# Four-layer GATv2 kernel in raw Bass: when DVE takes the linear score columns during the first layer's node phase

A Trainium2 kernel in raw Bass, reviewed for correctness before it was run.

## The reference

~~~python
import numpy as np
import jax
import jax.numpy as jnp
def _softmax(x, axis=-1):
    return jax.nn.softmax(x, axis=axis)
def _gelu(x):
    return jax.nn.gelu(x, approximate=True)
def _silu(x):
    return jax.nn.silu(x)
def _sigmoid(x):
    return jax.nn.sigmoid(x)
def _layernorm(x, axis=-1, eps=1e-05):
    m = jnp.mean(x, axis=axis, keepdims=True)
    v = jnp.var(x, axis=axis, keepdims=True)
    return (x - m) / jnp.sqrt(v + eps)
def _scatter_add(tgt, idx, src, axis=0):
    return tgt.at[idx].add(src)
def _segment_sum(src, seg, n):
    return jax.ops.segment_sum(src, seg, n)
kernel_name = 'mk_gnn_resnorm_d1_gnn_r32_0fb87e'
def setup_inputs(seed: int=0):
    np.random.seed(seed)
    _w = jnp.asarray
    def _rec_inputs():
        import jax
        import jax.numpy as jnp
        _gk = jax.random.key(seed)
        x = -0.0008691 + 1 * jax.random.normal(jax.random.fold_in(_gk, 1), (3125, 64), jnp.float32)
        _s = jax.random.randint(jax.random.fold_in(_gk, 2), (50000,), 0, 3125, jnp.int32)
        _d = jax.random.randint(jax.random.fold_in(_gk, 3), (50000,), 0, 3125, jnp.int32)
        _loop = jnp.arange(3125, dtype=jnp.int32)
        src = jnp.concatenate([_s, _d, _loop])
        dst = jnp.concatenate([_d, _s, _loop])
        _o = jnp.argsort(dst, stable=True)
        src = src[_o]
        dst = dst[_o]
        return (x, src, dst)
    x, src, dst = _rec_inputs()
    def _L0_gnn_setup():
        import jax, jax.numpy as jnp
        import numpy as np
        N = 625
        E = 10000
        F = 64
        H = 4
        G = 32
        EPS = 1e-05
        def _gatv2(x, src, dst, Wl, bl, Wr, br, att, bias):
            n = x.shape[0]
            h, c = att.shape
            xl = (x @ Wl + bl).reshape(n, h, c)
            xr = (x @ Wr + br).reshape(n, h, c)
            e = jax.nn.leaky_relu(xl[src] + xr[dst], 0.2)
            s = jnp.einsum('ehc,hc->eh', e, att)
            m = jax.ops.segment_max(s, dst, num_segments=n)
            a = jnp.exp(s - m[dst])
            alpha = a / jax.ops.segment_sum(a, dst, num_segments=n)[dst]
            out = jax.ops.segment_sum(alpha[:, :, None] * xl[src], dst, num_segments=n)
            return out.reshape(n, h * c) + bias
        key = jax.random.key(seed)
        ks = jax.random.split(key, 20)
        d = {}
        d['x'] = jax.random.normal(ks[0], (N, F), jnp.float32)
        d['edge_index'] = jax.random.randint(ks[1], (2, E), 0, N)
        d['batch'] = jnp.sort(jax.random.randint(ks[2], (N,), 0, G))
        layer_cfg = [('l0', F, H), ('l1', F * H, H), ('l2', F * H, H), ('l3', F * H, 1)]
        i = 3
        for name, ic, h in layer_cfg:
            kk = jax.random.split(ks[i], 3)
            i += 1
            scale = 1.0 / np.sqrt(ic)
            d[name + '_Wl'] = jax.random.normal(kk[0], (ic, h * F), jnp.float32) * scale
            d[name + '_bl'] = jnp.zeros((h * F,), jnp.float32)
            d[name + '_Wr'] = jax.random.normal(kk[1], (ic, h * F), jnp.float32) * scale
            d[name + '_br'] = jnp.zeros((h * F,), jnp.float32)
            d[name + '_att'] = jax.random.normal(kk[2], (h, F), jnp.float32) * (1.0 / np.sqrt(F))
            d[name + '_bias'] = jnp.zeros((h * F,), jnp.float32)
        d['ln_w'] = jnp.ones((F,), jnp.float32)
        d['ln_b'] = jnp.zeros((F,), jnp.float32)
        return d
    _L0_gnn_all = _L0_gnn_setup()
    _L0_gnn_in = {k: v for k, v in _L0_gnn_all.items() if k in ('l0_Wl', 'l0_bl', 'l0_Wr', 'l0_br', 'l0_att', 'l0_bias', 'l1_Wl', 'l1_bl', 'l1_Wr', 'l1_br', 'l1_att', 'l1_bias', 'l2_Wl', 'l2_bl', 'l2_Wr', 'l2_br', 'l2_att', 'l2_bias', 'l3_Wl', 'l3_bl', 'l3_Wr', 'l3_br', 'l3_att', 'l3_bias', 'ln_w', 'ln_b')}
    del _L0_gnn_all
    return {'x': x, 'src': src, 'dst': dst, 'L0_gnn_l0_Wl': _L0_gnn_in['l0_Wl'], 'L0_gnn_l0_bl': _L0_gnn_in['l0_bl'], 'L0_gnn_l0_Wr': _L0_gnn_in['l0_Wr'], 'L0_gnn_l0_br': _L0_gnn_in['l0_br'], 'L0_gnn_l0_att': _L0_gnn_in['l0_att'], 'L0_gnn_l0_bias': _L0_gnn_in['l0_bias'], 'L0_gnn_l1_Wl': _L0_gnn_in['l1_Wl'], 'L0_gnn_l1_bl': _L0_gnn_in['l1_bl'], 'L0_gnn_l1_Wr': _L0_gnn_in['l1_Wr'], 'L0_gnn_l1_br': _L0_gnn_in['l1_br'], 'L0_gnn_l1_att': _L0_gnn_in['l1_att'], 'L0_gnn_l1_bias': _L0_gnn_in['l1_bias'], 'L0_gnn_l2_Wl': _L0_gnn_in['l2_Wl'], 'L0_gnn_l2_bl': _L0_gnn_in['l2_bl'], 'L0_gnn_l2_Wr': _L0_gnn_in['l2_Wr'], 'L0_gnn_l2_br': _L0_gnn_in['l2_br'], 'L0_gnn_l2_att': _L0_gnn_in['l2_att'], 'L0_gnn_l2_bias': _L0_gnn_in['l2_bias'], 'L0_gnn_l3_Wl': _L0_gnn_in['l3_Wl'], 'L0_gnn_l3_bl': _L0_gnn_in['l3_bl'], 'L0_gnn_l3_Wr': _L0_gnn_in['l3_Wr'], 'L0_gnn_l3_br': _L0_gnn_in['l3_br'], 'L0_gnn_l3_att': _L0_gnn_in['l3_att'], 'L0_gnn_l3_bias': _L0_gnn_in['l3_bias'], 'L0_gnn_ln_w': _L0_gnn_in['ln_w'], 'L0_gnn_ln_b': _L0_gnn_in['ln_b']}
def reference(x, src, dst, L0_gnn_l0_Wl, L0_gnn_l0_bl, L0_gnn_l0_Wr, L0_gnn_l0_br, L0_gnn_l0_att, L0_gnn_l0_bias, L0_gnn_l1_Wl, L0_gnn_l1_bl, L0_gnn_l1_Wr, L0_gnn_l1_br, L0_gnn_l1_att, L0_gnn_l1_bias, L0_gnn_l2_Wl, L0_gnn_l2_bl, L0_gnn_l2_Wr, L0_gnn_l2_br, L0_gnn_l2_att, L0_gnn_l2_bias, L0_gnn_l3_Wl, L0_gnn_l3_bl, L0_gnn_l3_Wr, L0_gnn_l3_br, L0_gnn_l3_att, L0_gnn_l3_bias, L0_gnn_ln_w, L0_gnn_ln_b):
    import jax
    import jax.numpy as jnp
    def _L0_gnn_ref(x, edge_index, batch, l0_Wl, l0_bl, l0_Wr, l0_br, l0_att, l0_bias, l1_Wl, l1_bl, l1_Wr, l1_br, l1_att, l1_bias, l2_Wl, l2_bl, l2_Wr, l2_br, l2_att, l2_bias, l3_Wl, l3_bl, l3_Wr, l3_br, l3_att, l3_bias, ln_w, ln_b):
        import jax, jax.numpy as jnp
        import numpy as np
        N = 625
        E = 10000
        F = 64
        H = 4
        G = 32
        EPS = 1e-05
        def _gatv2(x, src, dst, Wl, bl, Wr, br, att, bias):
            n = x.shape[0]
            h, c = att.shape
            xl = (x @ Wl + bl).reshape(n, h, c)
            xr = (x @ Wr + br).reshape(n, h, c)
            e = jax.nn.leaky_relu(xl[src] + xr[dst], 0.2)
            s = jnp.einsum('ehc,hc->eh', e, att)
            m = jax.ops.segment_max(s, dst, num_segments=n)
            a = jnp.exp(s - m[dst])
            alpha = a / jax.ops.segment_sum(a, dst, num_segments=n)[dst]
            out = jax.ops.segment_sum(alpha[:, :, None] * xl[src], dst, num_segments=n)
            return out.reshape(n, h * c) + bias
        n = x.shape[0]
        loop = jnp.arange(n)
        src = jnp.concatenate([edge_index[0], loop])
        dst = jnp.concatenate([edge_index[1], loop])
        lrelu = lambda t: jax.nn.leaky_relu(t, 0.01)
        h = lrelu(_gatv2(x, src, dst, l0_Wl, l0_bl, l0_Wr, l0_br, l0_att, l0_bias))
        h = lrelu(_gatv2(h, src, dst, l1_Wl, l1_bl, l1_Wr, l1_br, l1_att, l1_bias))
        h = lrelu(_gatv2(h, src, dst, l2_Wl, l2_bl, l2_Wr, l2_br, l2_att, l2_bias))
        h = lrelu(_gatv2(h, src, dst, l3_Wl, l3_bl, l3_Wr, l3_br, l3_att, l3_bias)) + x
        cnt = jax.ops.segment_sum(jnp.ones((n,), h.dtype), batch, num_segments=G) * h.shape[1]
        mean = jax.ops.segment_sum(h.sum(-1), batch, num_segments=G) / cnt
        hc = h - mean[batch][:, None]
        var = jax.ops.segment_sum((hc * hc).sum(-1), batch, num_segments=G) / cnt
        return hc / jnp.sqrt(var + EPS)[batch][:, None] * ln_w + ln_b
    edge_index = jnp.stack([src, dst])
    batch0 = jnp.zeros((3125,), jnp.int32)
    x = _layernorm(x + _L0_gnn_ref(x, edge_index, batch0, L0_gnn_l0_Wl, L0_gnn_l0_bl, L0_gnn_l0_Wr, L0_gnn_l0_br, L0_gnn_l0_att, L0_gnn_l0_bias, L0_gnn_l1_Wl, L0_gnn_l1_bl, L0_gnn_l1_Wr, L0_gnn_l1_br, L0_gnn_l1_att, L0_gnn_l1_bias, L0_gnn_l2_Wl, L0_gnn_l2_bl, L0_gnn_l2_Wr, L0_gnn_l2_br, L0_gnn_l2_att, L0_gnn_l2_bias, L0_gnn_l3_Wl, L0_gnn_l3_bl, L0_gnn_l3_Wr, L0_gnn_l3_br, L0_gnn_l3_att, L0_gnn_l3_bias, L0_gnn_ln_w, L0_gnn_ln_b), axis=-1)
    return x
_drawn_inputs = setup_inputs
def setup_inputs(seed=0):
    import zlib
    import numpy as np
    out = dict(_drawn_inputs(seed))
    spreads = {'L0_gnn_l0_bl': (0.0, 0.8),
     'L0_gnn_l0_br': (0.0, 0.8),
     'L0_gnn_l0_bias': (0.0, 0.8),
     'L0_gnn_l1_bl': (0.0, 0.506),
     'L0_gnn_l1_br': (0.0, 0.8),
     'L0_gnn_l1_bias': (0.0, 0.525),
     'L0_gnn_l2_bl': (0.0, 0.338),
     'L0_gnn_l2_br': (0.0, 0.8),
     'L0_gnn_l2_bias': (0.0, 0.415),
     'L0_gnn_l3_bl': (0.0, 0.8),
     'L0_gnn_l3_br': (0.0, 0.8),
     'L0_gnn_l3_bias': (0.0, 0.8),
     'L0_gnn_ln_w': (1.0, 0.2),
     'L0_gnn_ln_b': (0.0, 0.1)}
    factors = {'L0_gnn_l0_Wl': 8.0,
     'L0_gnn_l0_Wr': 8.0,
     'L0_gnn_l0_att': 6.821,
     'L0_gnn_l1_Wl': 3.473,
     'L0_gnn_l1_Wr': 8.0,
     'L0_gnn_l1_att': 8.0,
     'L0_gnn_l2_Wr': 8.0,
     'L0_gnn_l2_att': 8.0,
     'L0_gnn_l3_Wr': 8.0,
     'L0_gnn_l3_att': 8.0}
    for name, (base, spread) in spreads.items():
        noise = np.random.default_rng([zlib.crc32(name.encode()), seed]).standard_normal(out[name].shape)
        drawn = base * np.exp(spread * noise) if base else spread * noise
        out[name] = jnp.asarray(drawn.astype(out[name].dtype))
    for name, factor in factors.items():
        out[name] = (out[name] * factor).astype(out[name].dtype)
    return out
~~~

## The kernel before

This version deadlocked:

~~~text
DeadlockException: Deadlock detected!
simulate(): machine quiescent with 25 timeline(s) still parked — deadlock:
  core 0 I-1171: parked on SemWait { wait: SyncWait { sync_type: semaphore, id: 141, ant_name: Some("q_taken"), wait_mode: sem_ge_imm, wait_value: Some(1), wait_reg: None }, receive_overhead_ns: 35 }
  core 0 I-1173: parked on DeviceAcquire { device: Engine { engine: Pool, component: WAIT_STAGE }, role: OTHER, parts: DeviceParts { mask: 65535, mode: 0 } }
  core 0 I-1174: parked on DeviceAcquire { device: Engine { engine: Pool, component: WAIT_STAGE }, role: OTHER, parts: DeviceParts { mask: 65535, mode: 0 } }
  core 0 I-1176: parked on DeviceAcquire { device: Engine { engine: Pool, component: WAIT_STAGE }, role: OTHER, parts: DeviceParts { mask: 65535, mode: 0 } }
  core 0 I-128830: parked on SemWait { wait: SyncWait { sync_type: semaphore, id: 142, ant_name: Some("third"), wait_mode: sem_ge_imm, wait_value: Some(2), wait_reg: None }, receive_overhead_ns: 7 }
  core 0 I-128831: parked on DeviceAcquire { device: Engine { engine: DVE, component: WAIT_STAGE }, role: OTHER, parts: DeviceParts { mask: 65535, mode: 0 } }
  core 0 I-128832: parked on DeviceAcquire { device: Engine { engine: DVE, component: WAIT_STAGE }, role: OTHER, parts: DeviceParts { mask: 65535, mode: 0 } }
  core 0 I-128834: parked on DeviceAcquire { device: Engine { engine: DVE, component: WAIT_STAGE }, role: OTHER, parts: DeviceParts { mask: 65535, mode: 0 } }
[cut]
~~~

Parts that the change does not touch are left out, as marked.

~~~python
from contextlib import ExitStack
import concourse.bass as bass
from concourse import mybir
F32 = mybir.dt.float32
BF16 = mybir.dt.bfloat16
I32 = mybir.dt.int32
U8 = mybir.dt.uint8
ALU = mybir.AluOpType
ACT = mybir.ActivationFunctionType
AX = mybir.AxisListType
P = 128
CT = 32
GT = 4
NG = CT // GT
HMAX = 4
LAG = NG + 5
PACE = 2 * CT + 1
BIG = 2.0 ** 100
SLOPE_ATT = 0.2
SLOPE_OUT = 0.01
EPS = 1e-5
PARTS = 3
MG = 13
MS = 7
SV = 20
SP_ = 3
SA = 4
DST0 = 4
SRC0 = 12
TURN0 = 15
LIST0 = 15
LATE0 = 7
def ceil_div(a, b):
    return -(-a // b)
def lin(c, a, b):
    i, k = c
    return a * k + b if i is None else i * (2 * a) + (a * k + b)
def shift(c, d):
    return (c[0], c[1] + d)
def program(nc, x, src, dst, layers, ln_w, ln_b, out):
    N, F = x.shape
    E = src.shape[0]
    NB = ceil_div(N, P)
    OT = ceil_div(E, P)
    NC = ceil_div(OT + NB - 1, CT)
    NC += NC % 2
    NT = NC * CT
    TG = ceil_div(NT, P)
    NL = len(layers)
    HS = [lay["att"].shape[0] for lay in layers]
    FS = [h * F for h in HS]
    FP = [max(f, P) for f in FS]
    WR = [FP[l] + HMAX for l in range(NL)]
    WS = [FS[l] + 2 * HS[l] for l in range(NL)]
    KI = [F] + FS[:-1]
    KC = [ceil_div(k, P) for k in KI]
    KP = [min(k, P) for k in KI]
    WROW, WSUM, FMAX = max(WR), max(WS), max(FS)
    AREA = NB * WROW
    EDIV = max(d for d in range(1, P + 1) if E % d == 0)
    EROW = E // EDIV
    LASTN = N - (NB - 1) * P
    NPAD = (OT + 1) * P - E
    W_DMAS = [0]
    for l in range(NL):
        W_DMAS.append(W_DMAS[-1] + 16 * (2 * KC[l] + HS[l]))
    W_DMAS = W_DMAS[1:]
    V_DMAS = 16 * 3
    NK = [f // P for f in FP]
    UNITS_BEFORE = [sum(NC * NG * NK[m] for m in range(l)) for l in range(NL)]
    STARTS = [NB * q // MG for q in range(MG + 1)]
    SELF = [NB * q // MS for q in range(MS + 1)]
    group_of = [q for q in range(MG) for _ in range(STARTS[q], STARTS[q + 1])]
    with ExitStack() as ctx:
        def sb(name, shape, dt=F32):
            return ctx.enter_context(nc.sbuf_tensor(name, shape, dt))
        def sem(name):
            return ctx.enter_context(nc.semaphore(name))
        def dram(name, shape, dt=F32):
            return nc.dram_tensor(name, shape, dt, kind="Internal").ap()
        dst_d = dram("dst_padded", (OT + 1, P), I32)
        src_d = dram("src_padded", (OT + 1, P), I32)
        loc_d = dram("loc_rows", (NT + 2 * GT, P), BF16)
        key_d = dram("key_rows", ((TG * P + 2) * P,))
        blk_d = dram("block_of_tile", (TG * P,), I32)
        table = [dram(f"table{l}", (NB * P, WR[l])) for l in range(NL)]
        ring = sb("ring", [P, 2 * CT * WROW])
        acc = sb("acc", [P, NB, WSUM])
        xr_parts = [[sb(f"xr_part{r}_{q}", [P, NB, P], BF16) for q in range(FMAX // P)] for r in range(PARTS)]
        s_self = sb("s_self", [P, NB, HMAX])
        ident = sb("ident", [P, P])
        iota_row = sb("iota_row", [P, P])
        iota_col = sb("iota_col", [P, 1])
        tile_no = sb("tile_no", [P, TG])
        block_edge = sb("block_edge", [P, NB - 1])
        ones = sb("ones", [P, P])
        fpad = sb("fpad", [1, P])
        loc_e = sb("loc_e", [P, TG * P])
        src_e = sb("src_e", [P, TG * P], I32)
        block_row = sb("block_row", [1, NT + 1], I32)
        block_bytes = sb("block_bytes", [1, NT], U8)
        pen_f = sb("pen_f", [P, NC, P], BF16)
        pen_b = sb("pen_b", [P, NC, P], BF16)
        chunk_cont = sb("chunk_cont", [1, NC])
        row_pen_f = sb("row_pen_f", [1, NC, CT], BF16)
        row_pen_b = sb("row_pen_b", [1, NC, CT], BF16)
        heads_pen_f = sb("heads_pen_f", [1, HMAX, CT + 1])
        heads_pen_b = sb("heads_pen_b", [1, HMAX, CT])
        carry_pen_f = sb("carry_pen_f", [1, NC, CT], BF16)
        carry_pen_b = sb("carry_pen_b", [1, NC, CT], BF16)
        locbc = sb("locbc", [P, 2, 2 * GT * P], BF16)
        oht = sb("oht", [P, 2, 2 * GT * P], BF16)
        oh = sb("oh", [P, 2, GT, P])
        relu_z = sb("relu_z", [P, 2, GT, 2, P])
        weighted = sb("weighted", [P, 2, GT, WSUM])
        score = sb("score", [P, P])
        run_fwd = sb("run_fwd", [P, P])
        run_bwd = sb("run_bwd", [P, P])
        edge_max = sb("edge_max", [P, P])
        shifted = sb("shifted", [P, P])
        max_last = sb("max_last", [P, P])
        prob_t = sb("prob_t", [P, P])
        prob_e = sb("prob_e", [P, 2, CT, HMAX])
        max_e = sb("max_e", [P, 2, CT, HMAX])
        run_in = sb("run_in", [1, HMAX, CT + 1])
        run_row = sb("run_row", [1, HMAX, CT + 1])
        back_row = sb("back_row", [1, HMAX, CT])
        linear = sb("linear", [P, P])
        carry_b = sb("carry_b", [1, HMAX, CT])
        boundary = sb("boundary", [1, 2, HMAX])
        first_hot = sb("first_hot", [1, P])
        carry_col = sb("carry_col", [P, 2 + HMAX])
        rescale = sb("rescale", [P, HMAX])
        bias_out = sb("bias_out", [P, FMAX])
        att_hi = sb("att_hi", [P, FMAX])
        att_lo = sb("att_lo", [P, FMAX])
        att_cols = sb("att_cols", [P, 2, 2 * CT - HMAX])
        node_mask = sb("node_mask", [P, NB])
        bias_part = sb("bias_part", [PARTS, 2, 2 * FMAX], BF16)
        bias_rows = sb("bias_rows", [PARTS, 2 * FMAX], BF16)
        ones_rows = sb("ones_rows", [PARTS, P], BF16)
        part_from = sb("part_from", [PARTS, PARTS])
        lnw = sb("lnw", [P, 2, F])
        tiny = sb("tiny", [P, 8])
        ps_z = ctx.enter_context(nc.psum_tensor("ps_z", [P, 3, 512], F32))
        ps_p = ctx.enter_context(nc.psum_tensor("ps_p", [P, 512], F32))
        ps_s = ctx.enter_context(nc.psum_tensor("ps_s", [P, 512], F32))
        ps_m = ctx.enter_context(nc.psum_tensor("ps_m", [P, 512], F32))
        ps_o = ctx.enter_context(nc.psum_tensor("ps_o", [P, 2, 512], F32))
        WIN = NC * (P + 2)
        SPARE = 2 * AREA + P
        assert SPARE + 4 * FMAX + 8 * NB * HMAX + 2 * (NT + 1) <= 2 * CT * WROW and AREA + NB * P + WIN <= SPARE
        spare = ring[:, SPARE:]
        weights = spare[:, 0:4 * FMAX].rearrange("p (k f) -> p k f", k=2)
        small = spare[:, 4 * FMAX:4 * FMAX + 8 * NB * HMAX].rearrange("p (k n) -> p k n", k=8)
        pads = weighted[0:1, 0, :, :].rearrange("o t f -> o (t f)")[:, 0:2 * NPAD].bitcast(I32).rearrange("o (k e) -> o k e", k=2)
        tmp = relu_z[:, :, :, :, :].rearrange("p a t k e -> p (a t k e)").rearrange("p (k f) -> p k f", f=FMAX)
        assert AREA + 4 * FMAX <= CT * WR[0] and max(WR) == WR[0] and (NC - 1) % 2 == 1
        bias_in, bias_rest = (ring[0:PARTS, AREA + k * 2 * FMAX:AREA + (k + 1) * 2 * FMAX] for k in range(2))
        PM_L, PM_F, PM_C, PM_B = P, 2 * P, 3 * P, 3 * P + 2
        PP_PROB, PP_MAX, PP_IOTA, PP_MERGE = 0, P, 2 * P, 3 * P
        dst_in = sem("dst_in")
        padded = sem("padded")
        const_ready = sem("const_ready")
        pool_own = sem("pool_own")
        dve_own = sem("dve_own")
        counts_ready = sem("counts_ready")
        counts_sum = sem("counts_sum")
        runs_ready = sem("runs_ready")
        rows_in = sem("rows_in")
        keys_ready = sem("keys_ready")
        prep_turned = sem("prep_turned")
        stored = sem("stored")
        keys_in = sem("keys_in")
        ends_ready = sem("ends_ready")
        ends_sum = sem("ends_sum")
        edge_rows = sem("edge_rows")
        edge_rows_in = sem("edge_rows_in")
        src_rows_in = sem("src_rows_in")
        key_ready = sem("key_ready")
        key_stored = sem("key_stored")
        blk_stored = sem("blk_stored")
        lists_ready = sem("lists_ready")
        pens_copied = sem("pens_copied")
        pens_ready = sem("pens_ready")
        x_room = sem("x_room")
        x_in = sem("x_in")
        att_room = sem("att_room")
        att_scaled = sem("att_scaled")
        vectors_in = sem("vectors_in")
        weights_in = sem("weights_in")
        att_ready = sem("att_ready")
        biases_ready = sem("biases_ready")
        bias_ready = sem("bias_ready")
        h_ready = sem("h_ready")
        turned = sem("turned")
        turned_out = sem("turned_out")
        projected = sem("projected")
        parted = sem("parted")
        second = sem("second")
        q_ready = sem("q_ready")
        rest_ready = sem("rest_ready")
        q_taken = sem("q_taken")
        third = sem("third")
        z_kept = sem("z_kept")
        taken = sem("taken")
        self_scored = sem("self_scored")
        self_summed = sem("self_summed")
        acc_clear = sem("acc_clear")
        q_kept = sem("q_kept")
        table_out = sem("table_out")
        table_again = sem("table_again")
        merge_ready = sem("merge_ready")
        merge_exp = sem("merge_exp")
        merge_weights = sem("merge_weights")
        self_ready = sem("self_ready")
        stat_ready = sem("stat_ready")
        stat_sum = sem("stat_sum")
        x_again_room = sem("x_again_room")
        root_go = sem("root_go")
        root_done = sem("root_done")
        result_ready = sem("result_ready")
        result_out = sem("result_out")
        gathered = [sem(f"gathered{j}") for j in range(2 * NG)]
        pool_go = sem("pool_go")
        loc_in = [sem(f"loc_in{j}") for j in range(2)]
        oht_ready = sem("oht_ready")
        z_ready = sem("z_ready")
        relu_ready = sem("relu_ready")
        linear_ready = sem("linear_ready")
        scored = sem("scored")
        sm_v = sem("sm_v")
# ... lines 233 to 263 left out
        TP = TG * P
# ... lines 265 to 303 left out
        DRAIN = LAG - 1
# ... lines 305 to 791 left out
        def _(dve):
# ... lines 793 to 912 left out
            def node_phase(l):
# ... lines 914 to 930 left out
                for b in range(NB):
# ... lines 932 to 943 left out
                    dve.tensor_tensor(acc[:, b, 0:fs], tab[:, b, 0:fs], xr, ALU.add).then_inc(z_kept, 1)
                    if l > 0 or 2 * (b - LATE0) + 1 >= b - 1:
                        due = range(max(0, b - 1), b)
                    else:
                        due = range(max(0, 2 * (b - LATE0)), max(0, 2 * (b - LATE0) + 2))
                    for a in due:
                        linear_columns(a)
# ... lines 951 to 1208 left out
LAYERS = 4
PART_NAMES = ["Wl", "bl", "Wr", "br", "att", "bias"]
def kernel(**inputs):
# ... lines 1212 to 1217 left out
    def given(name):
        a = np.ascontiguousarray(inputs[name])
        arrays[f"in_{name}"] = a
        return nc.dram_tensor(f"in_{name}", a.shape, mb.dt.from_np(a.dtype), kind="ExternalInput").ap()
# ... lines 1222 to 1224 left out
    out = nc.dram_tensor("out", x.shape, mb.dt.float32, kind="ExternalOutput").ap()
# ... lines 1226 to 1229 left out
~~~

## The change

In each layer's node phase, DVE forms the self-loop sum for every node block and also takes the linear score columns of the blocks. In layer 0 those column steps are held back by `LATE0` blocks, so that DVE starts on the projections first, and then run two per block until they have caught up. Later layers take them one block behind. Starting the held-back steps one block earlier lets Pool's wait on `q_taken` be met before DVE needs `third` to reach 2.

~~~diff
--- before.py
+++ after.py
@@ -28,9 +28,9 @@
 DST0 = 4
 SRC0 = 12
 TURN0 = 15
 LIST0 = 15
-LATE0 = 7
+LATE0 = 6
 def ceil_div(a, b):
     return -(-a // b)
 def lin(c, a, b):
     i, k = c
~~~

## The check

The check is the build for the chip, then a run in the instruction-level simulator with its race detector on. The run must end, and the outputs must be finite and agree with the reference within bounds. The ways it can end:

A. it passes
B. a data race: two accesses to the same memory (SBUF, PSUM or DRAM) that nothing orders, a PSUM bank conflict among them
C. a semaphore race: a wait that different increments can meet, or an increment or clear that is not ordered with a wait and can change what the wait sees
D. deadlock or hang: instructions wait on each other for ever, whether the build finds the cycle, the simulator stops, or the run times out
E. NaN or inf turns up in an output or on the way
F. wrong values: finite, but they differ from the reference by more than the check allows
G. a read of memory that was never written or still holds another tile's data, or an access out of bounds
H. the build refuses the kernel: no space, an operand or instruction that the hardware rules do not allow, or a check of the builder such as low-precision accumulation
I. the chip stops the program with an error

## The review, before the run

**What the change moves.** `LATE0` appears only in DVE's `node_phase`, where it chooses which `linear_columns(a)` follow the `z_kept` increment of block b. Shapes, dtypes, addresses and SBUF or PSUM sizes do not depend on it.

**The old cycle.** Pool was parked on `q_taken >= 1` and DVE on `third >= 2`. Engine streams run in order and meet only at semaphores; the Trainium skill's page "PSUM — Partial Sum Buffer" calls the ScalarE, VectorE and GpSimdE queues strict FIFO. The likely reading is that `linear_columns(0)` raises `q_taken`, that Pool must pass that wait before it raises `third` again, and that DVE stopped before its first `linear_columns`.

With 7, the first call came at the end of trip 7. With 6, it comes at the end of trip 6. This opens the cycle if DVE's `third >= 2` wait is in trip 7. It does not if that wait is in trip 6 or earlier. The lines holding that wait are omitted.

**Coverage of blocks in layer 0.** N = 3125 gives NB = 25. The switch to one-behind happens when `2 * (b - LATE0) + 1 >= b - 1`, which for `LATE0 = 6` means b >= 10.
- b = 0 to 5: both bounds clamp to 0, so `due` is empty.
- b = 6: 0, 1.
- b = 7: 2, 3.
- b = 8: 4, 5.
- b = 9: the test is 7 >= 8, false, so 6, 7.
- b = 10: the test is 9 >= 9, true, so `range(9, 10)`, which is 9 alone.
- b = 11 to 24: 10 to 23, one each. Block 24 presumably follows the loop.

Block 8 is never due. On trip 10 the doubled branch would have given 8 and 9, which catches up exactly. The `>=` leaves that branch one trip too early. In general block 2·LATE0 − 4 is lost: block 10 with the old value, block 8 now. The old run probably stopped before this could show.

**Consequence for the counts.** The visible loop calls `linear_columns` once for each of blocks 0 to 23 except block 8. Any semaphore raised once per call ends layer 0 one short.
- `q_taken`: a slot-reuse wait may survive. It trails the final count by the number of slots, and later calls fill the gap.
- `q_kept`: it is declared just before `table_out`, and its name suggests that it gates the table store. If the store waits for all 25 blocks, only 24 increments arrive and the store never starts. The `gathered` loads, PE and the later phases then park behind it.
- If the gate is not counted per call, block 8's `HMAX` linear columns in layer 0 are stored without having been written.

**Checked and safe.**
- Layers 1 to 3 take the `l > 0` arm and call blocks 0 to 23 in order, one behind.
- No block is called twice, and calls stay in ascending order.
- Each call has a < b, so it follows its own block's `acc` add in program order.
- The missing increment makes count-based reuse waits later rather than earlier, so it does not by itself admit an early overwrite.
- Numerics and the bf16 split of `xr` are untouched. No PSUM bank or operand rule is newly engaged.

**Least trusted place.** The hand-over between the two `due` branches, together with whatever counts `linear_columns` calls before the table store. The second doubt is whether one block earlier is enough for `third >= 2`. Both lead to a stop. A pass needs omitted code that picks up block 8, and nothing visible does.

Chances: A 0.13, B 0.03, C 0.02, D 0.66, E 0.06, F 0.03, G 0.05, H 0.01, I 0.01.

Forecast: D

## The result

The version read memory that it had not written, or went out of bounds.

~~~text
RuntimeError: Attempt to read data for sbuf tensor ring (id: 6) accessed memory that's partially uninitialized
~~~

## The repair

A later version passed the same check. Against the failing version:

~~~diff
--- before.py
+++ after.py
@@ -936,19 +936,19 @@
                     if b >= 6:
                         dve.wait_ge(third, l * NB + b - 5)
                     for q, f0, f1 in halves(fs):
                         ins = dve.tensor_tensor(rest_of(b, fs)[:, f0:f1], xr[:, f0:f1], xr_parts[0][q][:, b, 0:f1 - f0],
                                                 ALU.subtract)
                     ins.then_inc(rest_ready, 1)
                     if FP[l] > fs:
                         dve.memset(tab[:, b, fs:WR[l]], 0.0)
                     dve.tensor_tensor(acc[:, b, 0:fs], tab[:, b, 0:fs], xr, ALU.add).then_inc(z_kept, 1)
-                    if l > 0 or 2 * (b - LATE0) + 1 >= b - 1:
+                    if l > 0 or 2 * (b - LATE0) + 1 > b - 1:
                         due = range(max(0, b - 1), b)
                     else:
                         due = range(max(0, 2 * (b - LATE0)), max(0, 2 * (b - LATE0) + 2))
                     for a in due:
                         linear_columns(a)
                     if l == 0:
                         if b == DST0:
                             destinations()
                         elif b == SRC0:
~~~

## Why

**The fault.** In layer 0, DVE never runs `linear_columns` for block 8. The cause is the hand-over test `if l > 0 or 2 * (b - LATE0) + 1 >= b - 1:`, which leaves the two-per-block branch one trip too early.

**The arithmetic.** N = 3125 and P = 128 give NB = 25. With `LATE0 = 6` and l = 0:
- b = 9: the test is 7 >= 8, false, and `due` is 6, 7.
- b = 10: the test is 9 >= 9, true, and `due` is `range(9, 10)`, which is 9 alone.
- b = 11 and later: one block behind, so 10, 11 and so on.

The doubled branch on trip 10 would have given 8 and 9. Block 8 is in no `due` range, and no later trip goes back for it.

**From there to the message.** A table row is `WR[l]` = `FP[l] + HMAX` wide. In layer 0, fs = 256 and `FP[0]` = 256, so the row is 260 columns wide. The hunk shows `if FP[l] > fs:` before `dve.memset(tab[:, b, fs:WR[l]], 0.0)`. In layer 0 this is 256 > 256, false, so the memset does not fill columns 256 to 259.

By its name and place, `linear_columns` is most likely what writes them, and for block 8 it was skipped. A read of that block's full row then meets bytes never written. `tab` is most likely a view of `ring`, which fits the tool's "sbuf tensor ring" and "partially uninitialized".

**The earlier deadlock.** The hunk also shows `dve.wait_ge(third, l * NB + b - 5)` under `if b >= 6:`. It asks for 2 in layer 0 at b = 7. With `LATE0 = 7` the first `linear_columns` comes in code order after that wait, at the end of trip 7. With 6 it comes at the end of trip 6, before the wait. That fits the end of the old stall.

The early hand-over is older than this change. With 7 it would have lost block 10, at the switch on b = 12. The deadlocked run does not show this.

**The repair.** Its only changed line replaces `>=` by `>`. At b = 10, 9 > 9 is false, so `due` is 8, 9. At b = 11, 11 > 10 is true, so `due` is 10. The loop now takes blocks 0 to 23 once each and in order. This is a cure: the missing writes are made, and no read is narrowed or hidden behind a fill. The other lines of the hunk are context, and `LATE0 = 6` is not touched. The repaired version passed the same check.

**Not settled.** The message does not name the reading instruction. The store to `table[0]` is the likely one, but that is inference. The body of `linear_columns`, the definition of `tab`, the handling of block 24 and the counts that gate the store are not printed. That the run got as far as the read shows only that the waits before it were met.

## On a chip

The fault would probably show on a chip too. On the code, block 8's last `HMAX` columns in layer 0 would hold whatever bytes lay in `ring`. This rests on the arithmetic of `due` and the row width; no run on a chip is shown.

## The review in hindsight

The review found the cause exactly: "Block 8 is never due", with the right trip and the right general form, 2·LATE0 − 4. It also wrote the outcome down as a branch: "block 8's `HMAX` linear columns in layer 0 are stored without having been written". It then forecast D and gave G 0.05.

The step that decided the forecast is "Both lead to a stop." It assumed that `q_kept` or another semaphore is raised once per `linear_columns` call and that the table store waits for all 25. The support offered was the semaphore's name and its place in a list of declarations. No printed line increments it in that call or waits on it for that count.

The two consequences stood on unequal ground. The skipped block followed from the printed loop, and `WR = [FP[l] + HMAX for l in range(NL)]` with tables of width `WR[l]` suggested that four columns of the row hang on a further write. The stall needed an unseen increment and an unseen wait. The missing write deserved much more weight than 0.05.

The second doubt, whether one block earlier satisfies `third >= 2`, could not be closed then. The wait was in omitted lines.

## What to carry to other kernels

When a loop changes from a catch-up schedule to a steady one, list the items handled on the last trip of the first and the first trip of the second, with numbers, and check that none is lost or done twice. Equality in the switching test is the trip to work out by hand. When a deadlock is cleared, read the rest of that schedule again, because the code behind the stall may never have run. A skipped producer need not stall its reader: ask which bytes stay unwritten as well as which counts fall short.
